# A change to a kernel

A Trainium2 kernel in Tile for eight cores. Each change is traced through the code before it is run; then its result is given, and at the end why.

## The reference

~~~python
import numpy as np
import jax
import jax.numpy as jnp
def _softmax(x, axis=-1):
    return jax.nn.softmax(x, axis=axis)
def _gelu(x):
    return jax.nn.gelu(x, approximate=True)
def _silu(x):
    return jax.nn.silu(x)
def _sigmoid(x):
    return jax.nn.sigmoid(x)
def _layernorm(x, axis=-1, eps=1e-05):
    m = jnp.mean(x, axis=axis, keepdims=True)
    v = jnp.var(x, axis=axis, keepdims=True)
    return (x - m) / jnp.sqrt(v + eps)
def _scatter_add(tgt, idx, src, axis=0):
    return tgt.at[idx].add(src)
def _segment_sum(src, seg, n):
    return jax.ops.segment_sum(src, seg, n)
kernel_name = 'mk_seq_postln_d1_jaxref_r8_7c0e26'
def setup_float32(seed: int=0):
    np.random.seed(seed)
    _w = jnp.asarray
    def _L0_attn_setup():
        import jax, jax.numpy as jnp
        import numpy as np
        B, T, D = (1, 256, 512)
        H, G = (32, 8)
        HD = D // H
        REP = H // G
        KV_DIM = 2 * HD * G
        key = jax.random.key(0)
        k0, k1, k2, k3 = jax.random.split(key, 4)
        x = jax.random.normal(k0, (B, T, D), dtype=jnp.float32)
        Wq = jax.random.normal(k1, (D, D), dtype=jnp.float32) * 0.02
        Wkv = jax.random.normal(k2, (D, KV_DIM), dtype=jnp.float32) * 0.02
        Wo = jax.random.normal(k3, (D, D), dtype=jnp.float32) * 0.02
        bo = jnp.zeros((D,), dtype=jnp.float32)
        return {'x': x, 'Wq': Wq, 'Wkv': Wkv, 'Wo': Wo, 'bo': bo}
    _L0_attn_in = _L0_attn_setup()
    def _L0_ffn_setup():
        import jax, jax.numpy as jnp
        import numpy as np
        B_, S, D_IN, D_OUT = (4, 256, 512, 512)
        N, RANK, ALPHA = (8, 16, 32)
        SCALE = ALPHA / RANK
        key = jax.random.key(0)
        kx, ka, kb, kw, kbias = jax.random.split(key, 5)
        x = jax.random.normal(kx, (B_, S, D_IN), dtype=jnp.float32)
        lora_A = jax.random.normal(ka, (N, RANK, D_IN), dtype=jnp.float32) * (1.0 / np.sqrt(D_IN))
        lora_B = jax.random.normal(kb, (N, D_OUT, RANK), dtype=jnp.float32) * (1.0 / np.sqrt(RANK))
        W = jax.random.normal(kw, (D_OUT, D_IN), dtype=jnp.float32) * (1.0 / np.sqrt(D_IN))
        bias = jax.random.normal(kbias, (D_OUT,), dtype=jnp.float32) * 0.01
        lora_weights = jnp.full((N,), 1.0 / N, dtype=jnp.float32)
        return {'x': x, 'lora_A': lora_A, 'lora_B': lora_B, 'W': W, 'bias': bias, 'lora_weights': lora_weights}
    _L0_ffn_in = _L0_ffn_setup()
    _d = {'L0_attn_x': _L0_attn_in['x'], 'L0_attn_Wq': _L0_attn_in['Wq'], 'L0_attn_Wkv': _L0_attn_in['Wkv'], 'L0_attn_Wo': _L0_attn_in['Wo'], 'L0_attn_bo': _L0_attn_in['bo'], 'L0_ffn_lora_A': _L0_ffn_in['lora_A'], 'L0_ffn_lora_B': _L0_ffn_in['lora_B'], 'L0_ffn_W': _L0_ffn_in['W'], 'L0_ffn_bias': _L0_ffn_in['bias'], 'L0_ffn_lora_weights': _L0_ffn_in['lora_weights']}
    _x0 = _d['L0_attn_x']
    _d['L0_attn_x'] = jax.random.normal(jax.random.fold_in(jax.random.key(0), 1), (1, 1024, 512), dtype=_x0.dtype)
    del _x0
    return _d
def reference_float32(L0_attn_x, L0_attn_Wq, L0_attn_Wkv, L0_attn_Wo, L0_attn_bo, L0_ffn_lora_A, L0_ffn_lora_B, L0_ffn_W, L0_ffn_bias, L0_ffn_lora_weights):
    def _L0_attn_ref(x, Wq, Wkv, Wo, bo):
        import jax, jax.numpy as jnp
        import numpy as np
        B, T, D = (1, 256, 512)
        H, G = (32, 8)
        HD = D // H
        REP = H // G
        KV_DIM = 2 * HD * G
        b, t, d = x.shape
        q = jnp.dot(x, Wq).reshape(b, t, H, HD).transpose(0, 2, 1, 3)
        kv = jnp.dot(x, Wkv).reshape(b, t, G, 2, HD).transpose(2, 3, 0, 1, 4)
        k, v = (kv[:, 0], kv[:, 1])
        k = jnp.broadcast_to(k[:, :, None], (G, b, REP, t, HD)).reshape(b, H, t, HD)
        v = jnp.broadcast_to(v[:, :, None], (G, b, REP, t, HD)).reshape(b, H, t, HD)
        scores = jnp.einsum('bhqd,bhkd->bhqk', q, k)
        causal = jnp.triu(jnp.ones((t, t), dtype=bool), 1)
        scores = jnp.where(causal[None, None], -jnp.inf, scores)
        weights = jax.nn.softmax(scores * (1.0 / HD ** 0.5), axis=-1)
        ctx = jnp.einsum('bhqk,bhkd->bhqd', weights, v)
        ctx = ctx.transpose(0, 2, 1, 3).reshape(b, t, d)
        return jnp.dot(ctx, Wo) + bo
    def _L0_ffn_ref(x, lora_A, lora_B, W, bias, lora_weights):
        import jax, jax.numpy as jnp
        import numpy as np
        B_, S, D_IN, D_OUT = (4, 256, 512, 512)
        N, RANK, ALPHA = (8, 16, 32)
        SCALE = ALPHA / RANK
        h = jnp.einsum('bsd,nrd->nbsr', x, lora_A)
        coef = (SCALE * lora_weights)[:, None, None]
        lora_out = jnp.einsum('nbsr,nor->bso', h, lora_B * coef)
        base = jnp.einsum('bsd,od->bso', x, W) + bias
        return base + lora_out
    x = L0_attn_x
    x = _layernorm(x + _L0_attn_ref(x, L0_attn_Wq, L0_attn_Wkv, L0_attn_Wo, L0_attn_bo), axis=-1)
    x = _layernorm(x + _L0_ffn_ref(x, L0_ffn_lora_A, L0_ffn_lora_B, L0_ffn_W, L0_ffn_bias, L0_ffn_lora_weights), axis=-1)
    return x
_drawn_inputs = setup_float32
def setup_float32(seed=0):
    import zlib
    import numpy as np
    out = dict(_drawn_inputs(seed))
    spreads = {'L0_attn_bo': (0.0, 0.1), 'L0_ffn_lora_weights': (0.125, 0.2)}
    factors = {'L0_attn_Wq': 8.0, 'L0_attn_Wkv': 3.362, 'L0_attn_Wo': 3.759, 'L0_ffn_bias': 8.0}
    for name, (base, spread) in spreads.items():
        noise = np.random.default_rng([zlib.crc32(name.encode()), seed]).standard_normal(out[name].shape)
        drawn = base * np.exp(spread * noise) if base else spread * noise
        out[name] = jnp.asarray(drawn.astype(out[name].dtype))
    for name, factor in factors.items():
        out[name] = (out[name] * factor).astype(out[name].dtype)
    return out
def setup_inputs():
    return {k: jnp.asarray(v).astype(jnp.bfloat16) for k, v in setup_float32(0).items()}
def reference(**inputs):
    out = reference_float32(**{k: v.astype(jnp.float32) for k, v in inputs.items()})
    return jax.tree.map(lambda v: v.astype(jnp.bfloat16), out)
~~~

## The kernel

This version passes the check below.

~~~python
import numpy as np
import ml_dtypes
import concourse.bass as bass
import concourse.tile as tile
from concourse import mybir
from concourse.libnrt import PhysicalAddress, get_dma_mask_from_physical, logical_to_physical_core_id
BF = mybir.dt.bfloat16
F32 = mybir.dt.float32
ACT = mybir.ActivationFunctionType
ALU = mybir.AluOpType
EPS = 1e-5
def input_shard_spec():
    return {}
def kernel(tc, ins, outs):
    nc = tc.nc
    x = ins["L0_attn_x"]
    wq, wkv, wo, bo = ins["L0_attn_Wq"], ins["L0_attn_Wkv"], ins["L0_attn_Wo"], ins["L0_attn_bo"]
    la, lb, w, bias, lw = (ins["L0_ffn_lora_A"], ins["L0_ffn_lora_B"], ins["L0_ffn_W"],
                           ins["L0_ffn_bias"], ins["L0_ffn_lora_weights"])
    out = outs[0]
    bf = ml_dtypes.bfloat16
    cst_np = np.zeros((128, 130), np.float32)
    cst_np[:, :128] = np.eye(128)
    cst_np[:, 128] = (np.arange(128) // 16) % 2 == 0
    cst_np[:, 129] = (np.arange(128) // 16) % 2 == 1
    cst_d = nc.inline_tensor(cst_np.astype(bf), name="cst")
    k_, i_ = np.arange(128)[:, None], np.arange(16)[None, :]
    msk_np = np.stack([(k_ <= 8 * i_ + c) for c in range(8)]).astype(np.float32)
    msk_d = nc.inline_tensor(msk_np.astype(bf), name="msk")
    with (
        tc.sbuf_pool(name="const", bufs=1) as cp,
        tc.sbuf_pool(name="xr", bufs=3) as xp,
        tc.sbuf_pool(name="pp", bufs=4) as pp,
        tc.sbuf_pool(name="wk", bufs=2) as wk,
        tc.psum_pool(name="pacc", bufs=1) as pacc,
        tc.psum_pool(name="ps", bufs=2) as psS,
        tc.psum_pool(name="pj", bufs=2) as pj,
    ):
        pid = nc.sync.partition_id()
        xs = cp.tile([128, 512], BF, name="xs")
        cst = cp.tile([128, 130], BF, name="cst")
        msk = cp.tile([128, 16], BF, name="msk")
        wq_s = cp.tile([128, 4, 512], BF, name="wq_s")
        wkv_s = cp.tile([128, 4, 256], BF, name="wkv_s")
        xa = cp.tile([128, 8, 512], BF, name="xa")
        wo_s = cp.tile([128, 4, 512], BF, name="wo_s")
        w_s = cp.tile([128, 4, 512], BF, name="w_s")
        la_s = cp.tile([128, 512], BF, name="la_s")
        lb_s = cp.tile([128, 4, 8, 16], BF, name="lb_s")
        lw_s = cp.tile([128, 8], BF, name="lw_s")
        bo_s = cp.tile([1, 512], BF, name="bo_s")
        bias_s = cp.tile([128, 512], BF, name="bias_s")
        xr = x[0].rearrange("(kb p) d -> p kb d", p=128)
        xi = x[0].rearrange("(i c) d -> i c d", c=8)
        nc.scalar.dma_start(out=cst[:], in_=cst_d[:, :])
        nc.sync.dma_start(out=xa[:, 0, :], in_=xr[:, 0, :])
        nc.sync.dma_start(out=xs[:].unsqueeze(1), in_=xi[:, bass.ds(pid, 1), :])
        nc.scalar.dma_start(out=wq_s[:], in_=wq.rearrange("(kt p) n -> p kt n", p=128))
        nc.scalar.dma_start(out=wkv_s[:], in_=wkv.rearrange("(kt p) n -> p kt n", p=128))
        nc.sync.dma_start(out=msk[:].unsqueeze(1), in_=msk_d.rearrange("c k i -> k c i")[:, bass.ds(pid, 1), :])
        nc.sync.dma_start(out=xa[:, 1, :], in_=xr[:, 1, :])
        nc.sync.dma_start(out=xa[:, 2:4, :], in_=xr[:, 2:4, :])
        nc.sync.dma_start(out=xa[:, 4:8, :], in_=xr[:, 4:8, :])
        nc.sync.dma_start(out=w_s[:], in_=w.rearrange("(kt p) n -> p kt n", p=128))
        nc.sync.dma_start(out=la_s[:], in_=la.rearrange("n r d -> (n r) d"))
        for ob in range(4):
            nc.sync.dma_start(out=lb_s[:, ob], in_=lb.rearrange("n (ob o) r -> o ob n r", o=128)[:, ob])
        nc.sync.dma_start(out=lw_s[:], in_=lw[:].unsqueeze(0).to_broadcast([128, 8]))
        wo_v = wo.rearrange("(g r d) n -> g r d n", g=8, r=4)
        for g in range(8):
            nc.sync.dma_start(out=wo_s[16 * g : 16 * g + 16], in_=wo_v[g].rearrange("r d n -> d r n"))
        nc.sync.dma_start(out=bo_s[:], in_=bo[:].unsqueeze(0))
        nc.sync.dma_start(out=bias_s[:], in_=bias[:].unsqueeze(0).to_broadcast([128, 512]))
        ident = cst[:, 0:128]
        ones = cp.tile([128, 2, 32], BF, name="ones")
        vp = cp.tile([128, 8, 8, 32], BF, name="vp")
        row1 = cp.tile([1, 128], BF, name="row1")
        negm = cp.tile([128, 128], BF, name="negm")
        nc.vector.memset(ones[:], 0.0)
        nc.vector.memset(ones[:, 0, 0:16], 1.0)
        nc.vector.memset(ones[:, 1, 16:32], 1.0)
        nc.gpsimd.memset(vp[:], 0.0)
        nc.gpsimd.memset(row1[:], 1.0)
        nc.gpsimd.memset(negm[:], -1.0 / 512)
        def transpose_block(src, name):
            ps = pj.tile([128, 4, 128], BF, name="tp", tag="pj")
            for t in range(4):
                nc.tensor.transpose(ps[:, t, :], src[:, 128 * t : 128 * t + 128], ident)
            dst = xp.tile([128, 4, 128], BF, name=name)
            nc.vector.tensor_copy(dst[:], ps[:])
            return dst
        xsT = transpose_block(xs, "xsT")
        qps = pj.tile([128, 4, 128], F32, name="qps", tag="pj")
        wq_v = wq_s[:].rearrange("p kt (g r d) -> p kt r g d", g=8, r=4)
        wqr = cp.tile([128, 4, 4, 128], BF, name="wqr")
        for r in range(4):
            nc.vector.tensor_copy(wqr[:, r].rearrange("p kt (g d) -> p kt g d", g=8), wq_v[:, :, r])
        for r in range(4):
            for t in range(4):
                nc.tensor.matmul(qps[:, r, :], lhsT=wqr[:, r, t, :], rhs=xsT[:, t, :], start=(t == 0), stop=(t == 3))
        qT = [cp.tile([128, 4, 128], BF, name=f"qT{p}") for p in range(2)]
        evod = cp.tile([128, 2], F32, name="evod")
        nc.vector.tensor_copy(evod[:], cst[:, 128:130])
        nc.scalar.activation(qT[0][:], qps[:], ACT.Copy, scale=evod[:, 0:1])
        nc.vector.tensor_scalar(qT[1][:], qps[:], evod[:, 1:2], None, op0=ALU.mult)
        kT = cp.tile([128, 8, 128], BF, name="kT")
        accV = pacc.tile([128, 4, 128], F32, name="accV")
        accL = pacc.tile([128, 4, 128], F32, name="accL")
        wk_v = wkv_s[:].rearrange("p kt (g two d) -> p kt two g d", g=8, two=2)
        wkc = cp.tile([128, 4, 128], BF, name="wkc")
        nc.vector.tensor_copy(wkc[:].rearrange("p kt (g d) -> p kt g d", g=8), wk_v[:, :, 0])
        vpv = vp[:].rearrange("p kb (j e) c -> p kb j (e c)", e=2)
        def project(kb):
            xT = transpose_block(xa[:, kb, :], "xT")
            kps = pj.tile([128, 128], F32, name="kps", tag="pj")
            for t in range(4):
                nc.tensor.matmul(kps[:], lhsT=wkc[:, t, :], rhs=xT[:, t, :], start=(t == 0), stop=(t == 3))
            nc.vector.tensor_copy(kT[:, kb, :], kps[:])
            vps = pj.tile([128, 4, 2, 16], F32, name="vps", tag="pj")
            for t in range(4):
                nc.tensor.matmul(vps[:], lhsT=xT[:, t, :], rhs=wk_v[:, t, 1], start=(t == 0), stop=(t == 3))
            for e in range(2):
                nc.vector.tensor_copy(vpv[:, kb, :, 48 * e : 48 * e + 16], vps[:, :, e, :])
        def attend(kb):
            ni = 128 - 16 * kb
            ng = 1 if kb < 4 else 2
            for b0 in range(4 // ng):
                S = psS.tile([128, 2, 512], F32, name="S")
                Sv = S[:, :, 0 : ng * 4 * ni].rearrange("p b (g r i) -> p b g r i", g=ng, r=4)
                groups = []
                for bk in range(2):
                    for gg in range(ng):
                        g = (2 * b0 + bk) if ng == 1 else 2 * (2 * b0 + bk) + gg
                        j = g // 2
                        groups.append((g, bk, gg))
                        nc.tensor.matmul(Sv[:, bk, gg], lhsT=kT[32 * j : 32 * j + 32, kb, :],
                                         rhs=qT[g % 2][32 * j : 32 * j + 32, :, 16 * kb : 128],
                                         start=True, stop=True)
                P = pp.tile([128, 2, 512], BF, name="P")
                nc.scalar.activation(P[:, :, 0 : ng * 4 * ni], S[:, :, 0 : ng * 4 * ni], ACT.Exp, scale=0.25)
                Pv = P[:, :, 0 : ng * 4 * ni].rearrange("p b (g r i) -> p b g r i", g=ng, r=4)
                Pm = P[:, :, 0 : ng * 4 * ni].rearrange("p b (gr i) -> p b gr i", i=ni)[:, :, :, 0:16]
                nc.vector.tensor_tensor(Pm, Pm, msk[:].unsqueeze(1).unsqueeze(1).to_broadcast([128, 2, 4 * ng, 16]), op=ALU.mult)
                for lhs, acc in ((0, accV), (1, accL)):
                    for g, bk, gg in groups:
                        j = g // 2
                        l = vp[:, kb, g, :] if lhs == 0 else ones[:, g % 2, :]
                        nc.tensor.matmul(acc[32 * j : 32 * j + 32, :, 16 * kb : 128], lhsT=l, rhs=Pv[:, bk, gg],
                                         start=(kb == 0 and g % 2 == 0), stop=(kb == 7 and g % 2 == 1),
                                         skip_group_check=True)
        project(0)
        attend(0)
        project(1)
        attend(1)
        project(2)
        project(3)
        attend(2)
        attend(3)
        for kb in range(4, 8):
            project(kb)
        lw2 = cp.tile([128, 8], F32, name="lw2")
        nc.gpsimd.tensor_scalar(lw2[:], lw_s[:], 2.0, None, op0=ALU.mult)
        lbs = cp.tile([128, 4, 128], BF, name="lbs")
        for ob in range(4):
            nc.gpsimd.tensor_tensor(lbs[:, ob].rearrange("p (n r) -> p n r", n=8), lb_s[:, ob],
                                    lw2[:].unsqueeze(2).to_broadcast([128, 8, 16]), op=ALU.mult)
        attend(4)
        bps = pj.tile([128, 4, 128], BF, name="bps", tag="pj")
        for ob in range(4):
            nc.tensor.transpose(bps[:, ob, :], lbs[:, ob, :], ident)
        bsT = cp.tile([128, 512], BF, name="bsT")
        nc.vector.tensor_copy(bsT[:], bps[:].rearrange("p a b -> p (a b)"))
        w1 = cp.tile([128, 4, 512], BF, name="w1")
        for t in range(4):
            wps = pj.tile([128, 512], F32, name="wps", tag="pj")
            nc.tensor.matmul(wps[:], lhsT=la_s[:, 128 * t : 128 * t + 128], rhs=bsT[:], start=True, stop=False, skip_group_check=True)
            for ob in range(4):
                nc.tensor.matmul(wps[:, 128 * ob : 128 * ob + 128], lhsT=w_s[:, ob, 128 * t : 128 * t + 128], rhs=ident,
                                 start=False, stop=False, skip_group_check=True)
            nc.tensor.matmul(wps[:, 128 * t : 128 * t + 128], lhsT=ident, rhs=ident, start=False, stop=True, skip_group_check=True)
            nc.vector.tensor_copy(w1[:, t, :], wps[:])
        cps = pj.tile([128, 512], F32, name="cps", tag="pj")
        for t in range(4):
            nc.tensor.matmul(cps[:], lhsT=negm[:], rhs=w1[:, t, :], start=(t == 0), stop=(t == 3))
        cm = cp.tile([128, 512], F32, name="cm")
        nc.vector.tensor_copy(cm[:], cps[:])
        w2 = cp.tile([128, 4, 512], BF, name="w2")
        for t in range(4):
            nc.gpsimd.tensor_tensor(w2[:, t, :], w1[:, t, :], cm[:], op=ALU.add)
        attend(5)
        attend(6)
        attend(7)
        rec = wk.tile([128, 4, 128], F32, name="rec")
        nc.vector.reciprocal(rec[:], accL[:])
        ctxT = wk.tile([128, 4, 128], BF, name="ctxT")
        nc.vector.tensor_tensor(ctxT[:], accV[:], rec[:], op=ALU.mult)
        y = pj.tile([128, 512], F32, name="y", tag="pj")
        nc.tensor.matmul(y[:], lhsT=row1[:], rhs=bo_s[:], start=True, stop=False)
        nc.tensor.matmul(y[:], lhsT=ident, rhs=xs[:], start=False, stop=False)
        for r in range(4):
            nc.tensor.matmul(y[:], lhsT=ctxT[:, r, :], rhs=wo_s[:, r, :], start=False, stop=(r == 3))
        yb = wk.tile([128, 512], BF, name="yb")
        nc.scalar.copy(yb[:], y[:])
        st = wk.tile([128, 6], F32, name="st")
        nc.vector.bn_stats(st[:], y[:])
        mv = wk.tile([128, 2], F32, name="mv")
        nc.vector.bn_aggr(mv[:], st[:])
        epst = cp.tile([128, 1], F32, name="epst")
        nc.gpsimd.memset(epst[:], EPS)
        std = wk.tile([128, 1], F32, name="std")
        nc.scalar.activation(std[:], mv[:, 1:2], ACT.Sqrt, bias=epst[:])
        eps2 = wk.tile([128, 1], F32, name="eps2")
        nc.vector.tensor_scalar(eps2[:], mv[:, 1:2], EPS, EPS, op0=ALU.add, op1=ALU.mult)
        tps = pj.tile([128, 4, 128], BF, name="tps", tag="pj")
        for t in range(4):
            nc.tensor.transpose(tps[:, t, :], yb[:, 128 * t : 128 * t + 128], ident)
        yT = wk.tile([128, 4, 128], BF, name="yT")
        nc.vector.tensor_copy(yT[:], tps[:])
        z = pj.tile([128, 512], F32, name="z", tag="pj")
        for t in range(4):
            nc.tensor.matmul(z[:], lhsT=yT[:, t, :], rhs=w2[:, t, :], start=(t == 0), stop=(t == 3))
        u = wk.tile([128, 512], F32, name="u")
        nc.vector.scalar_tensor_tensor(u[:], bias_s[:], std[:], z[:], op0=ALU.mult, op1=ALU.add)
        st2 = wk.tile([128, 6], F32, name="st2")
        nc.vector.bn_stats(st2[:], u[:])
        mv2 = wk.tile([128, 2], F32, name="mv2")
        nc.vector.bn_aggr(mv2[:], st2[:])
        sd2 = wk.tile([128, 1], F32, name="sd2")
        nc.scalar.activation(sd2[:], mv2[:, 1:2], ACT.Sqrt, bias=eps2[:])
        rs2 = wk.tile([128, 1], F32, name="rs2")
        nc.vector.reciprocal(rs2[:], sd2[:])
        mine = cp.tile([128, 512], BF, name="mine")
        nc.vector.tensor_scalar(mine[:], u[:], mv2[:, 0:1], rs2[:], op0=ALU.subtract, op1=ALU.mult)
        every = cp.tile([128, 7, 512], BF, name="every")
        nc.gpsimd.memset(every[:], 0.0)
        with tc.collective(replica_groups=[list(range(8))], shared_outs=[every[:]], sems=1) as cc:
            (recv,) = cc.sems
            for arm in tc.SwitchCoreId([mybir.EngineType.Pool]):
                rank = arm.logical % 8
                base = arm.logical - rank
                def route(r):
                    src = logical_to_physical_core_id(base + r, arm.node_id_4)
                    dst = logical_to_physical_core_id(base, arm.node_id_4)
                    return PhysicalAddress.from_phys(dst, node_id=arm.pa.node_id), get_dma_mask_from_physical(src, dst)
                if rank == 0:
                    cc.wait_entry_barrier(synchronizes=[every[:]])
                    cc.wait_inc(recv, sum(route(r)[1].bit_count() for r in range(1, 8)), acquire=[every[:]])
                else:
                    to, mask = route(rank)
                    cc.remote_dma(every[:, rank - 1, :], mine[:], remote_sem=recv, pid=to.pnc,
                                  routing_id=to.rid, dma_engine_mask=mask)
        ov = out[0].rearrange("(i c) d -> i c d", c=8)
        nc.scalar.dma_start(out=ov[:, 0, :], in_=mine[:])
        nc.sync.dma_start(out=ov[:, 1:8, :], in_=every[:])
~~~

## The check

Each version is built for the chip and then run in the instruction-level simulator with its race detector on. The run must end, and the outputs must be finite and agree with the reference within bounds. A version can fail by a data race, a semaphore race, a deadlock, NaN or inf, wrong values, a read of memory that it has not written, or a refusal by the build. The simulator fills memory that was never written with NaN and refuses most reads of bytes that still belong to an earlier tile. Tile gives a tile its slot at its first write; tiles of one tag take their slots in the order in which the code first writes them, while other ready work may be reordered; a deadlock over slots is found when the kernel is built.

## Change 1, to the kernel above

~~~diff
--- before.py
+++ after.py
@@ -1,3 +1,4 @@
+import contextlib
 import numpy as np
 import ml_dtypes
 import concourse.bass as bass
@@ -6,8 +7,11 @@
 from concourse.libnrt import PhysicalAddress, get_dma_mask_from_physical, logical_to_physical_core_id
 BF = mybir.dt.bfloat16
 F32 = mybir.dt.float32
+U32 = mybir.dt.uint32
 ACT = mybir.ActivationFunctionType
 ALU = mybir.AluOpType
+ENG = mybir.EngineType
+AX = mybir.AxisListType
 EPS = 1e-5
 def input_shard_spec():
     return {}
@@ -18,28 +22,26 @@
     la, lb, w, bias, lw = (ins["L0_ffn_lora_A"], ins["L0_ffn_lora_B"], ins["L0_ffn_W"],
                            ins["L0_ffn_bias"], ins["L0_ffn_lora_weights"])
     out = outs[0]
-    bf = ml_dtypes.bfloat16
-    cst_np = np.zeros((128, 130), np.float32)
-    cst_np[:, :128] = np.eye(128)
-    cst_np[:, 128] = (np.arange(128) // 16) % 2 == 0
-    cst_np[:, 129] = (np.arange(128) // 16) % 2 == 1
-    cst_d = nc.inline_tensor(cst_np.astype(bf), name="cst")
     k_, i_ = np.arange(128)[:, None], np.arange(16)[None, :]
-    msk_np = np.stack([(k_ <= 8 * i_ + c) for c in range(8)]).astype(np.float32)
-    msk_d = nc.inline_tensor(msk_np.astype(bf), name="msk")
+    tab_np = np.zeros((8, 128, 18), np.float32)
+    for c in range(8):
+        tab_np[c, :, :16] = k_ <= 8 * i_ + c
+        tab_np[c, :, 16] = (np.arange(128) // 16) % 2 == 0
+        tab_np[c, :, 17] = (np.arange(128) // 16) % 2 == 1
+    tab_d = nc.inline_tensor(tab_np.astype(ml_dtypes.bfloat16), name="tab")
     with (
         tc.sbuf_pool(name="const", bufs=1) as cp,
         tc.sbuf_pool(name="xr", bufs=3) as xp,
         tc.sbuf_pool(name="pp", bufs=4) as pp,
         tc.sbuf_pool(name="wk", bufs=2) as wk,
+        tc.psum_pool(name="pS", bufs=1) as pS,
         tc.psum_pool(name="pacc", bufs=1) as pacc,
-        tc.psum_pool(name="ps", bufs=2) as psS,
         tc.psum_pool(name="pj", bufs=2) as pj,
+        contextlib.ExitStack() as stack,
+        tc.manual_schedule(engines={ENG.PE, ENG.Activation, ENG.DVE, ENG.Pool, ENG.SP}),
     ):
-        pid = nc.sync.partition_id()
         xs = cp.tile([128, 512], BF, name="xs")
-        cst = cp.tile([128, 130], BF, name="cst")
-        msk = cp.tile([128, 16], BF, name="msk")
+        tab = cp.tile([128, 18], BF, name="tab")
         wq_s = cp.tile([128, 4, 512], BF, name="wq_s")
         wkv_s = cp.tile([128, 4, 256], BF, name="wkv_s")
         xa = cp.tile([128, 8, 512], BF, name="xa")
@@ -49,193 +51,259 @@
         lb_s = cp.tile([128, 4, 8, 16], BF, name="lb_s")
         lw_s = cp.tile([128, 8], BF, name="lw_s")
         bo_s = cp.tile([1, 512], BF, name="bo_s")
-        bias_s = cp.tile([128, 512], BF, name="bias_s")
+        bias_s = cp.tile([1, 512], BF, name="bias_s")
         xr = x[0].rearrange("(kb p) d -> p kb d", p=128)
         xi = x[0].rearrange("(i c) d -> i c d", c=8)
-        nc.scalar.dma_start(out=cst[:], in_=cst_d[:, :])
-        nc.sync.dma_start(out=xa[:, 0, :], in_=xr[:, 0, :])
+        nc.scalar.dma_start(out=wq_s[:], in_=wq.rearrange("(kt p) n -> p kt n", p=128))
+        nc.scalar.dma_start(out=xa[:, 0, :], in_=xr[:, 0, :])
+        nc.scalar.preload_act_table_set("natural_log_exp_and_others")
+        pid = nc.sync.partition_id()
         nc.sync.dma_start(out=xs[:].unsqueeze(1), in_=xi[:, bass.ds(pid, 1), :])
-        nc.scalar.dma_start(out=wq_s[:], in_=wq.rearrange("(kt p) n -> p kt n", p=128))
-        nc.scalar.dma_start(out=wkv_s[:], in_=wkv.rearrange("(kt p) n -> p kt n", p=128))
-        nc.sync.dma_start(out=msk[:].unsqueeze(1), in_=msk_d.rearrange("c k i -> k c i")[:, bass.ds(pid, 1), :])
+        nc.sync.dma_start(out=wkv_s[:], in_=wkv.rearrange("(kt p) n -> p kt n", p=128))
+        nc.sync.dma_start(out=tab[:].unsqueeze(1), in_=tab_d.rearrange("c k i -> k c i")[:, bass.ds(pid, 1), :])
         nc.sync.dma_start(out=xa[:, 1, :], in_=xr[:, 1, :])
         nc.sync.dma_start(out=xa[:, 2:4, :], in_=xr[:, 2:4, :])
         nc.sync.dma_start(out=xa[:, 4:8, :], in_=xr[:, 4:8, :])
         nc.sync.dma_start(out=w_s[:], in_=w.rearrange("(kt p) n -> p kt n", p=128))
+        wo_v = wo.rearrange("(g r d) n -> r g d n", g=8, r=4)
+        for r in range(4):
+            nc.sync.dma_start(out=wo_s[:, r, :], in_=wo_v[r])
         nc.sync.dma_start(out=la_s[:], in_=la.rearrange("n r d -> (n r) d"))
+        nc.sync.dma_start(out=lw_s[:], in_=lw[:].unsqueeze(0).to_broadcast([128, 8]))
         for ob in range(4):
             nc.sync.dma_start(out=lb_s[:, ob], in_=lb.rearrange("n (ob o) r -> o ob n r", o=128)[:, ob])
-        nc.sync.dma_start(out=lw_s[:], in_=lw[:].unsqueeze(0).to_broadcast([128, 8]))
-        wo_v = wo.rearrange("(g r d) n -> g r d n", g=8, r=4)
-        for g in range(8):
-            nc.sync.dma_start(out=wo_s[16 * g : 16 * g + 16], in_=wo_v[g].rearrange("r d n -> d r n"))
         nc.sync.dma_start(out=bo_s[:], in_=bo[:].unsqueeze(0))
-        nc.sync.dma_start(out=bias_s[:], in_=bias[:].unsqueeze(0).to_broadcast([128, 512]))
-        ident = cst[:, 0:128]
+        nc.sync.dma_start(out=bias_s[:], in_=bias[:].unsqueeze(0))
+        zero = cp.tile([128, 512], BF, name="zero")
         ones = cp.tile([128, 2, 32], BF, name="ones")
         vp = cp.tile([128, 8, 8, 32], BF, name="vp")
         row1 = cp.tile([1, 128], BF, name="row1")
-        negm = cp.tile([128, 128], BF, name="negm")
+        epst = cp.tile([128, 1], F32, name="epst")
+        ocol = cp.tile([128, 2], BF, name="ocol")
+        ident = cp.tile([128, 128], BF, name="ident")
+        every = [cp.tile([64, 7, 512], BF, name=f"every{h}") for h in range(2)]
+        nc.vector.memset(zero[:], 0.0)
         nc.vector.memset(ones[:], 0.0)
         nc.vector.memset(ones[:, 0, 0:16], 1.0)
         nc.vector.memset(ones[:, 1, 16:32], 1.0)
-        nc.gpsimd.memset(vp[:], 0.0)
-        nc.gpsimd.memset(row1[:], 1.0)
-        nc.gpsimd.memset(negm[:], -1.0 / 512)
-        def transpose_block(src, name):
+        nc.vector.memset(vp[:].rearrange("p a b c -> p (a b c)").bitcast(U32), 0)
+        nc.gpsimd.memset(ident[:], 1.0)
+        nc.gpsimd.affine_select(out=ident[:], in_=ident[:], compare_op=ALU.is_equal, fill=0.0, base=0,
+                                pattern=[[-1, 128]], channel_multiplier=1)
+        nc.vector.memset(row1[:], 1.0)
+        nc.vector.memset(epst[:], EPS)
+        nc.vector.memset(ocol[:, 0:1], 1.0 / 512)
+        nc.vector.memset(ocol[:, 1:2], -1.0 / 512)
+        for h in range(2):
+            nc.gpsimd.memset(every[h][:].rearrange("p a b -> p (a b)").bitcast(U32), 0)
+        S = pS.tile([128, 4, 2, 256], F32, name="S")
+        acc = [pacc.tile([128, 2, 4, 64], F32, name=f"acc{h}") for h in range(2)]
+        for _ in range(8):
+            nc.tensor.matmul(S[:, 0], lhsT=zero[:, 0:128], rhs=zero[:], start=True, stop=True)
+        xTs = {}
+        def transpose_block(key, src, evac):
             ps = pj.tile([128, 4, 128], BF, name="tp", tag="pj")
             for t in range(4):
-                nc.tensor.transpose(ps[:, t, :], src[:, 128 * t : 128 * t + 128], ident)
-            dst = xp.tile([128, 4, 128], BF, name=name)
-            nc.vector.tensor_copy(dst[:], ps[:])
-            return dst
-        xsT = transpose_block(xs, "xsT")
-        qps = pj.tile([128, 4, 128], F32, name="qps", tag="pj")
-        wq_v = wq_s[:].rearrange("p kt (g r d) -> p kt r g d", g=8, r=4)
+                nc.tensor.transpose(ps[:, t, :], src[:, 128 * t : 128 * t + 128], ident[:])
+            dst = cp.tile([128, 4, 128], BF, name="xsT") if key == "own" else xp.tile([128, 4, 128], BF, name="xT")
+            evac(dst[:], ps[:])
+            xTs[key] = dst
+        def dve_copy(o, i):
+            nc.vector.tensor_copy(o, i)
+        def act_copy(o, i):
+            nc.scalar.copy(o, i)
+        kT = cp.tile([128, 8, 128], BF, name="kT")
         wqr = cp.tile([128, 4, 4, 128], BF, name="wqr")
-        for r in range(4):
-            nc.vector.tensor_copy(wqr[:, r].rearrange("p kt (g d) -> p kt g d", g=8), wq_v[:, :, r])
-        for r in range(4):
-            for t in range(4):
-                nc.tensor.matmul(qps[:, r, :], lhsT=wqr[:, r, t, :], rhs=xsT[:, t, :], start=(t == 0), stop=(t == 3))
+        wkc = cp.tile([128, 4, 128], BF, name="wkc")
+        evod = cp.tile([128, 2], F32, name="evod")
         qT = [cp.tile([128, 4, 128], BF, name=f"qT{p}") for p in range(2)]
-        evod = cp.tile([128, 2], F32, name="evod")
-        nc.vector.tensor_copy(evod[:], cst[:, 128:130])
-        nc.scalar.activation(qT[0][:], qps[:], ACT.Copy, scale=evod[:, 0:1])
-        nc.vector.tensor_scalar(qT[1][:], qps[:], evod[:, 1:2], None, op0=ALU.mult)
-        kT = cp.tile([128, 8, 128], BF, name="kT")
-        accV = pacc.tile([128, 4, 128], F32, name="accV")
-        accL = pacc.tile([128, 4, 128], F32, name="accL")
         wk_v = wkv_s[:].rearrange("p kt (g two d) -> p kt two g d", g=8, two=2)
-        wkc = cp.tile([128, 4, 128], BF, name="wkc")
-        nc.vector.tensor_copy(wkc[:].rearrange("p kt (g d) -> p kt g d", g=8), wk_v[:, :, 0])
-        vpv = vp[:].rearrange("p kb (j e) c -> p kb j (e c)", e=2)
-        def project(kb):
-            xT = transpose_block(xa[:, kb, :], "xT")
-            kps = pj.tile([128, 128], F32, name="kps", tag="pj")
-            for t in range(4):
-                nc.tensor.matmul(kps[:], lhsT=wkc[:, t, :], rhs=xT[:, t, :], start=(t == 0), stop=(t == 3))
-            nc.vector.tensor_copy(kT[:, kb, :], kps[:])
-            vps = pj.tile([128, 4, 2, 16], F32, name="vps", tag="pj")
-            for t in range(4):
-                nc.tensor.matmul(vps[:], lhsT=xT[:, t, :], rhs=wk_v[:, t, 1], start=(t == 0), stop=(t == 3))
-            for e in range(2):
-                nc.vector.tensor_copy(vpv[:, kb, :, 48 * e : 48 * e + 16], vps[:, :, e, :])
-        def attend(kb):
-            ni = 128 - 16 * kb
-            ng = 1 if kb < 4 else 2
-            for b0 in range(4 // ng):
-                S = psS.tile([128, 2, 512], F32, name="S")
-                Sv = S[:, :, 0 : ng * 4 * ni].rearrange("p b (g r i) -> p b g r i", g=ng, r=4)
-                groups = []
-                for bk in range(2):
-                    for gg in range(ng):
-                        g = (2 * b0 + bk) if ng == 1 else 2 * (2 * b0 + bk) + gg
-                        j = g // 2
-                        groups.append((g, bk, gg))
-                        nc.tensor.matmul(Sv[:, bk, gg], lhsT=kT[32 * j : 32 * j + 32, kb, :],
-                                         rhs=qT[g % 2][32 * j : 32 * j + 32, :, 16 * kb : 128],
-                                         start=True, stop=True)
-                P = pp.tile([128, 2, 512], BF, name="P")
-                nc.scalar.activation(P[:, :, 0 : ng * 4 * ni], S[:, :, 0 : ng * 4 * ni], ACT.Exp, scale=0.25)
-                Pv = P[:, :, 0 : ng * 4 * ni].rearrange("p b (g r i) -> p b g r i", g=ng, r=4)
-                Pm = P[:, :, 0 : ng * 4 * ni].rearrange("p b (gr i) -> p b gr i", i=ni)[:, :, :, 0:16]
-                nc.vector.tensor_tensor(Pm, Pm, msk[:].unsqueeze(1).unsqueeze(1).to_broadcast([128, 2, 4 * ng, 16]), op=ALU.mult)
-                for lhs, acc in ((0, accV), (1, accL)):
-                    for g, bk, gg in groups:
-                        j = g // 2
-                        l = vp[:, kb, g, :] if lhs == 0 else ones[:, g % 2, :]
-                        nc.tensor.matmul(acc[32 * j : 32 * j + 32, :, 16 * kb : 128], lhsT=l, rhs=Pv[:, bk, gg],
-                                         start=(kb == 0 and g % 2 == 0), stop=(kb == 7 and g % 2 == 1),
-                                         skip_group_check=True)
-        project(0)
-        attend(0)
-        project(1)
-        attend(1)
-        project(2)
-        project(3)
-        attend(2)
-        attend(3)
-        for kb in range(4, 8):
-            project(kb)
+        def project_T(kb):
+            transpose_block(kb, xa[:, kb, :], dve_copy)
+        kv_ps = {}
+        def project_K(kb):
+            kv_ps[kb] = pj.tile([128, 2, 128], F32, name="kvps", tag="pj")
+            for t in range(4):
+                nc.tensor.matmul(kv_ps[kb][:, 0, :], lhsT=wkc[:, t, :], rhs=xTs[kb][:, t, :], start=(t == 0), stop=(t == 3),
+                                 skip_group_check=True)
+            nc.vector.tensor_copy(kT[:, kb, :], kv_ps[kb][:, 0, :])
+        def project_V(kb):
+            vps = kv_ps[kb][:, 1, :].rearrange("p (j e d) -> p j e d", j=4, e=2)
+            for t in range(4):
+                nc.tensor.matmul(vps, lhsT=xTs[kb][:, t, :], rhs=wk_v[:, t, 1], start=(t == 0), stop=(t == 3),
+                                 skip_group_check=True)
+            nc.vector.tensor_copy(vp[:, kb].rearrange("p (j e) (h d) -> p j (e h) d", e=2, h=2)[:, :, 0::3, :], vps)
+        def project_KV(kb):
+            project_K(kb)
+            project_V(kb)
+        def project_Q(h):
+            hs = slice(64 * h, 64 * h + 64)
+            qps = pj.tile([128, 4, 64], F32, name="qps", tag="pj")
+            for r in range(4):
+                for t in range(4):
+                    nc.tensor.matmul(qps[:, r, :], lhsT=wqr[:, t, r, :], rhs=xTs["own"][:, t, hs],
+                                     start=(t == 0), stop=(t == 3))
+            if h == 0:
+                nc.scalar.activation(qT[0][:, :, hs], qps[:], ACT.Copy, scale=evod[:, 0:1])
+            else:
+                nc.vector.tensor_scalar(qT[0][:, :, hs], qps[:], evod[:, 0:1], None, op0=ALU.mult)
+            nc.vector.tensor_scalar(qT[1][:, :, hs], qps[:], evod[:, 1:2], None, op0=ALU.mult)
+        batches = [(0, kb, e) for kb in range(4) for e in range(2)] + [(1, kb, e) for kb in range(8) for e in range(2)]
+        P_of = {}
+        def cut(n):
+            h, kb, e = batches[n]
+            lo = max(0, 16 * kb - 64 * h)
+            return h, kb, e, lo, 64 - lo
+        def scores(n):
+            h, kb, e, lo, wi = cut(n)
+            for j in range(4):
+                nc.tensor.matmul(S[:, j, n % 2, 0 : 4 * wi].rearrange("p (r i) -> p r i", r=4),
+                                 lhsT=kT[32 * j : 32 * j + 32, kb, :],
+                                 rhs=qT[e][32 * j : 32 * j + 32, :, 64 * h + lo : 64 * h + 64], start=True, stop=True)
+        def exps(n):
+            h, kb, e, lo, wi = cut(n)
+            P = P_of[n] = pp.tile([128, 4, 256], BF, name="P")
+            nc.scalar.activation(P[:, :, 0 : 4 * wi], S[:, :, n % 2, 0 : 4 * wi], ACT.Exp, scale=0.25)
+        def masks(n):
+            h, kb, e, lo, wi = cut(n)
+            if kb // 4 == h:
+                P = P_of[n][:, :, 0 : 4 * wi].rearrange("p j (r i) -> p j r i", r=4)[:, :, :, 0:16]
+                nc.vector.tensor_tensor(P, P, tab[:, 0:16].unsqueeze(1).unsqueeze(1).to_broadcast([128, 4, 4, 16]),
+                                        op=ALU.mult)
+        def weigh(n):
+            h, kb, e, lo, wi = cut(n)
+            P = P_of[n][:, :, 0 : 4 * wi].rearrange("p j (r i) -> p j r i", r=4)
+            for a in range(2):
+                for j in range(4):
+                    nc.tensor.matmul(acc[h][32 * j : 32 * j + 32, a, :, lo:64],
+                                     lhsT=vp[:, kb, 2 * j + e, :] if a == 0 else ones[:, e, :], rhs=P[:, j],
+                                     start=(kb == 0 and e == 0 and a == 0), stop=(kb == 4 * h + 3 and e == 1),
+                                     skip_group_check=True)
         lw2 = cp.tile([128, 8], F32, name="lw2")
-        nc.gpsimd.tensor_scalar(lw2[:], lw_s[:], 2.0, None, op0=ALU.mult)
         lbs = cp.tile([128, 4, 128], BF, name="lbs")
-        for ob in range(4):
-            nc.gpsimd.tensor_tensor(lbs[:, ob].rearrange("p (n r) -> p n r", n=8), lb_s[:, ob],
-                                    lw2[:].unsqueeze(2).to_broadcast([128, 8, 16]), op=ALU.mult)
-        attend(4)
-        bps = pj.tile([128, 4, 128], BF, name="bps", tag="pj")
-        for ob in range(4):
-            nc.tensor.transpose(bps[:, ob, :], lbs[:, ob, :], ident)
         bsT = cp.tile([128, 512], BF, name="bsT")
-        nc.vector.tensor_copy(bsT[:], bps[:].rearrange("p a b -> p (a b)"))
-        w1 = cp.tile([128, 4, 512], BF, name="w1")
-        for t in range(4):
+        w2 = cp.tile([128, 4, 512], BF, name="w2")
+        wsum = cp.tile([128, 4], F32, name="wsum")
+        woc = cp.tile([128, 4, 512], BF, name="woc")
+        bsum = cp.tile([1, 1], F32, name="bsum")
+        boc = cp.tile([1, 512], BF, name="boc")
+        nmr = cp.tile([1, 2, 128], BF, name="nmr")
+        scr = cp.tile([128, 4, 256], F32, name="scr")
+        def pool_weights():
+            half = 256
+            src = wo_s[:]
+            while half:
+                nc.gpsimd.tensor_tensor(scr[:, :, 0:half], src[:, :, 0:half], src[:, :, half : 2 * half], op=ALU.add)
+                src = scr[:]
+                half //= 2
+            nc.gpsimd.tensor_scalar(wsum[:], scr[:, :, 0], 1.0 / 512, None, op0=ALU.mult)
+            nc.gpsimd.tensor_scalar(lw2[:], lw_s[:], 2.0, None, op0=ALU.mult)
+            for ob in range(4):
+                nc.gpsimd.tensor_tensor(lbs[:, ob].rearrange("p (n r) -> p n r", n=8), lb_s[:, ob],
+                                        lw2[:].unsqueeze(2).to_broadcast([128, 8, 16]), op=ALU.mult)
+        def center_bo():
+            nc.vector.tensor_scalar(boc[:], bo_s[:], 1.0 / 512, 0.0, op0=ALU.mult, op1=ALU.add, accum_out=bsum[:])
+            nc.vector.tensor_scalar(boc[:], bo_s[:], bsum[:], None, op0=ALU.subtract)
+        def center_wo(r):
+            nc.vector.tensor_scalar(woc[:, r, :], wo_s[:, r, :], wsum[:, r : r + 1], None, op0=ALU.subtract)
+        def lora_T():
+            bps = pj.tile([128, 4, 128], BF, name="bps", tag="pj")
+            for ob in range(4):
+                nc.tensor.transpose(bps[:, ob, :], lbs[:, ob, :], ident[:])
+            nc.vector.tensor_copy(bsT[:], bps[:].rearrange("p a b -> p (a b)"))
+        def ffn_weight(t):
             wps = pj.tile([128, 512], F32, name="wps", tag="pj")
-            nc.tensor.matmul(wps[:], lhsT=la_s[:, 128 * t : 128 * t + 128], rhs=bsT[:], start=True, stop=False, skip_group_check=True)
+            nc.tensor.matmul(wps[:], lhsT=la_s[:, 128 * t : 128 * t + 128], rhs=bsT[:], start=True, stop=False,
+                             skip_group_check=True)
             for ob in range(4):
-                nc.tensor.matmul(wps[:, 128 * ob : 128 * ob + 128], lhsT=w_s[:, ob, 128 * t : 128 * t + 128], rhs=ident,
-                                 start=False, stop=False, skip_group_check=True)
-            nc.tensor.matmul(wps[:, 128 * t : 128 * t + 128], lhsT=ident, rhs=ident, start=False, stop=True, skip_group_check=True)
-            nc.vector.tensor_copy(w1[:, t, :], wps[:])
-        cps = pj.tile([128, 512], F32, name="cps", tag="pj")
-        for t in range(4):
-            nc.tensor.matmul(cps[:], lhsT=negm[:], rhs=w1[:, t, :], start=(t == 0), stop=(t == 3))
-        cm = cp.tile([128, 512], F32, name="cm")
-        nc.vector.tensor_copy(cm[:], cps[:])
-        w2 = cp.tile([128, 4, 512], BF, name="w2")
-        for t in range(4):
-            nc.gpsimd.tensor_tensor(w2[:, t, :], w1[:, t, :], cm[:], op=ALU.add)
-        attend(5)
-        attend(6)
-        attend(7)
-        rec = wk.tile([128, 4, 128], F32, name="rec")
-        nc.vector.reciprocal(rec[:], accL[:])
-        ctxT = wk.tile([128, 4, 128], BF, name="ctxT")
-        nc.vector.tensor_tensor(ctxT[:], accV[:], rec[:], op=ALU.mult)
-        y = pj.tile([128, 512], F32, name="y", tag="pj")
-        nc.tensor.matmul(y[:], lhsT=row1[:], rhs=bo_s[:], start=True, stop=False)
-        nc.tensor.matmul(y[:], lhsT=ident, rhs=xs[:], start=False, stop=False)
-        for r in range(4):
-            nc.tensor.matmul(y[:], lhsT=ctxT[:, r, :], rhs=wo_s[:, r, :], start=False, stop=(r == 3))
-        yb = wk.tile([128, 512], BF, name="yb")
-        nc.scalar.copy(yb[:], y[:])
-        st = wk.tile([128, 6], F32, name="st")
-        nc.vector.bn_stats(st[:], y[:])
-        mv = wk.tile([128, 2], F32, name="mv")
-        nc.vector.bn_aggr(mv[:], st[:])
-        epst = cp.tile([128, 1], F32, name="epst")
-        nc.gpsimd.memset(epst[:], EPS)
-        std = wk.tile([128, 1], F32, name="std")
-        nc.scalar.activation(std[:], mv[:, 1:2], ACT.Sqrt, bias=epst[:])
-        eps2 = wk.tile([128, 1], F32, name="eps2")
-        nc.vector.tensor_scalar(eps2[:], mv[:, 1:2], EPS, EPS, op0=ALU.add, op1=ALU.mult)
-        tps = pj.tile([128, 4, 128], BF, name="tps", tag="pj")
-        for t in range(4):
-            nc.tensor.transpose(tps[:, t, :], yb[:, 128 * t : 128 * t + 128], ident)
-        yT = wk.tile([128, 4, 128], BF, name="yT")
-        nc.vector.tensor_copy(yT[:], tps[:])
-        z = pj.tile([128, 512], F32, name="z", tag="pj")
-        for t in range(4):
-            nc.tensor.matmul(z[:], lhsT=yT[:, t, :], rhs=w2[:, t, :], start=(t == 0), stop=(t == 3))
-        u = wk.tile([128, 512], F32, name="u")
-        nc.vector.scalar_tensor_tensor(u[:], bias_s[:], std[:], z[:], op0=ALU.mult, op1=ALU.add)
-        st2 = wk.tile([128, 6], F32, name="st2")
-        nc.vector.bn_stats(st2[:], u[:])
-        mv2 = wk.tile([128, 2], F32, name="mv2")
-        nc.vector.bn_aggr(mv2[:], st2[:])
-        sd2 = wk.tile([128, 1], F32, name="sd2")
-        nc.scalar.activation(sd2[:], mv2[:, 1:2], ACT.Sqrt, bias=eps2[:])
-        rs2 = wk.tile([128, 1], F32, name="rs2")
-        nc.vector.reciprocal(rs2[:], sd2[:])
-        mine = cp.tile([128, 512], BF, name="mine")
-        nc.vector.tensor_scalar(mine[:], u[:], mv2[:, 0:1], rs2[:], op0=ALU.subtract, op1=ALU.mult)
-        every = cp.tile([128, 7, 512], BF, name="every")
-        nc.gpsimd.memset(every[:], 0.0)
-        with tc.collective(replica_groups=[list(range(8))], shared_outs=[every[:]], sems=1) as cc:
-            (recv,) = cc.sems
-            for arm in tc.SwitchCoreId([mybir.EngineType.Pool]):
+                nc.tensor.matmul(wps[:, 128 * ob : 128 * ob + 128], lhsT=w_s[:, ob, 128 * t : 128 * t + 128],
+                                 rhs=ident[:], start=False, stop=False, skip_group_check=True)
+            nc.tensor.matmul(wps[:, 128 * t : 128 * t + 128], lhsT=ident[:], rhs=ident[:], start=False, stop=True,
+                             skip_group_check=True)
+            nc.vector.tensor_copy(w2[:, t, :], wps[:])
+        def own_mean():
+            mps = pj.tile([1, 128], F32, name="mps", tag="pj")
+            for t in range(4):
+                nc.tensor.matmul(mps[:], lhsT=ocol[:, 1:2], rhs=xTs["own"][:, t, :], start=(t == 0), stop=(t == 3))
+            nc.vector.tensor_copy(nmr[:, 0, :], mps[:])
+            nc.vector.tensor_tensor(nmr[:, 1, :], mps[:], nmr[:, 0, :], op=ALU.subtract)
+        T = [dict(), dict()]
+        def normalise(h):
+            lnl = wk.tile([128, 256], F32, name="lnl")
+            rec = wk.tile([128, 256], F32, name="rec")
+            ctxT = T[h]["ctxT"] = wk.tile([128, 4, 64], BF, name="ctxT")
+            nc.scalar.activation(lnl[:], acc[h][:, 1].rearrange("p r i -> p (r i)"), ACT.Ln)
+            nc.scalar.activation(rec[:], lnl[:], ACT.Exp, scale=-1.0)
+            nc.vector.tensor_tensor(ctxT[:], acc[h][:, 0], rec[:].rearrange("p (r i) -> p r i", r=4), op=ALU.mult)
+        def y_start(h):
+            hs = slice(64 * h, 64 * h + 64)
+            yp = T[h]["yp"] = pj.tile([128, 512], F32, name="yp", tag="pj")
+            for t in range(4):
+                o = yp[:, 64 * t : 64 * t + 64]
+                nc.tensor.matmul(o, lhsT=ident[:], rhs=xTs["own"][:, t, hs], start=True, stop=False, skip_group_check=True)
+                nc.tensor.matmul(o, lhsT=boc[:, 128 * t : 128 * t + 128], rhs=row1[:, 0:64], start=False, stop=False,
+                                 skip_group_check=True)
+                for a in range(2):
+                    nc.tensor.matmul(o, lhsT=row1[:], rhs=nmr[:, a, hs], start=False, stop=False, skip_group_check=True)
+        def y_finish(h):
+            yp, ctxT = T[h]["yp"], T[h]["ctxT"]
+            for t in range(4):
+                for r in range(4):
+                    nc.tensor.matmul(yp[:, 64 * t : 64 * t + 64], lhsT=woc[:, r, 128 * t : 128 * t + 128], rhs=ctxT[:, r, :],
+                                     start=False, stop=(r == 3), skip_group_check=True)
+            yT = T[h]["yT"] = wk.tile([128, 256], BF, name="yT")
+            sq = T[h]["sq"] = wk.tile([128, 256], BF, name="sq")
+            nc.vector.tensor_copy(yT[:], yp[:, 0:256])
+            if h == 0:
+                nc.gpsimd.tensor_tensor(sq[:], yT[:], yT[:], op=ALU.mult)
+            else:
+                nc.scalar.activation(sq[:], yp[:, 0:256], ACT.Square)
+        def ffn(h):
+            yp, yT, sq = T[h]["yp"], T[h]["yT"], T[h]["sq"]
+            z = T[h]["z"] = pj.tile([64, 512], F32, name="z", tag="pj")
+            lnr = wk.tile([1, 64], F32, name="lnr")
+            stdr = wk.tile([1, 64], BF, name="stdr")
+            eps2 = T[h]["eps2"] = wk.tile([64, 1], F32, name="eps2")
+            for t in range(2):
+                nc.tensor.matmul(z[:], lhsT=yT[:, 64 * t : 64 * t + 64], rhs=w2[:, t, :], start=(t == 0), stop=False,
+                                 skip_group_check=True)
+            for t in range(4):
+                nc.tensor.matmul(yp[0:1, 256:320], lhsT=ocol[:, 0:1], rhs=sq[:, 64 * t : 64 * t + 64], start=(t == 0),
+                                 stop=(t == 3), skip_group_check=True)
+            for t in range(4):
+                nc.tensor.matmul(yp[0:64, 320:321], lhsT=sq[:, 64 * t : 64 * t + 64], rhs=ocol[:, 0:1], start=(t == 0),
+                                 stop=(t == 3), skip_group_check=True)
+            nc.scalar.activation(lnr[:], yp[0:1, 256:320], ACT.Ln, bias=epst[0:1])
+            nc.scalar.activation(stdr[:], lnr[:], ACT.Exp, scale=0.5)
+            nc.vector.tensor_scalar(eps2[:], yp[0:64, 320:321], EPS, EPS, op0=ALU.add, op1=ALU.mult)
+            for t in range(2, 4):
+                nc.tensor.matmul(z[:], lhsT=yT[:, 64 * t : 64 * t + 64], rhs=w2[:, t, :], start=False, stop=False,
+                                 skip_group_check=True)
+            nc.tensor.matmul(z[:], lhsT=stdr[:], rhs=bias_s[:], start=False, stop=True, skip_group_check=True)
+        def final_stats(h):
+            z = T[h]["z"]
+            st2 = wk.tile([64, 6], F32, name="st2")
+            mv2 = T[h]["mv2"] = wk.tile([64, 2], F32, name="mv2")
+            nc.vector.bn_stats(st2[:], z[:])
+            nc.vector.bn_aggr(mv2[:], st2[:])
+        def final(h):
+            z, mv2 = T[h]["z"], T[h]["mv2"]
+            lnv = wk.tile([64, 1], F32, name="lnv")
+            rs2 = wk.tile([64, 1], F32, name="rs2")
+            mine = T[h]["mine"] = cp.tile([64, 512], BF, name=f"mine{h}")
+            nc.scalar.activation(lnv[:], mv2[:, 1:2], ACT.Ln, bias=T[h]["eps2"][:])
+            nc.scalar.activation(rs2[:], lnv[:], ACT.Exp, scale=-0.5)
+            if h == 0:
+                nc.vector.tensor_scalar(mine[:], z[:], mv2[:, 0:1], rs2[:], op0=ALU.subtract, op1=ALU.mult)
+            else:
+                nmr2 = wk.tile([64, 1], F32, name="nmr2")
+                nc.vector.tensor_scalar(nmr2[:], mv2[:, 0:1], rs2[:], -1.0, op0=ALU.mult, op1=ALU.mult)
+                nc.scalar.activation(mine[:, 256:512], z[:, 256:512], ACT.Identity, scale=rs2[:], bias=nmr2[:])
+                nc.vector.tensor_scalar(mine[:, 0:256], z[:, 0:256], mv2[:, 0:1], rs2[:], op0=ALU.subtract, op1=ALU.mult)
+        ov = out[0].rearrange("(h i c) d -> h i c d", h=2, c=8)
+        def send(h, cc):
+            mine, got, recv = T[h]["mine"], every[h], cc.sems[h]
+            for arm in tc.SwitchCoreId([ENG.Pool]):
                 rank = arm.logical % 8
                 base = arm.logical - rank
                 def route(r):
@@ -243,12 +311,65 @@
                     dst = logical_to_physical_core_id(base, arm.node_id_4)
                     return PhysicalAddress.from_phys(dst, node_id=arm.pa.node_id), get_dma_mask_from_physical(src, dst)
                 if rank == 0:
-                    cc.wait_entry_barrier(synchronizes=[every[:]])
-                    cc.wait_inc(recv, sum(route(r)[1].bit_count() for r in range(1, 8)), acquire=[every[:]])
+                    cc.wait_entry_barrier(synchronizes=[every[0][:], every[1][:]])
+                    cc.wait_inc(recv, sum(route(r)[1].bit_count() for r in range(1, 8)), acquire=[got[:]])
                 else:
                     to, mask = route(rank)
-                    cc.remote_dma(every[:, rank - 1, :], mine[:], remote_sem=recv, pid=to.pnc,
+                    cc.remote_dma(got[:, rank - 1, :], mine[:], remote_sem=recv, pid=to.pnc,
                                   routing_id=to.rid, dma_engine_mask=mask)
-        ov = out[0].rearrange("(i c) d -> i c d", c=8)
-        nc.scalar.dma_start(out=ov[:, 0, :], in_=mine[:])
-        nc.sync.dma_start(out=ov[:, 1:8, :], in_=every[:])
+            nc.sync.dma_start(out=ov[h, :, 0, :], in_=mine[:])
+            nc.sync.dma_start(out=ov[h, :, 1:8, :], in_=got[:])
+        wq_v = wq_s[:].rearrange("p kt (g r d) -> p kt r g d", g=8, r=4)
+        for r in range(4):
+            nc.vector.tensor_copy(wqr[:, :, r].rearrange("p kt (g d) -> p kt g d", g=8), wq_v[:, :, r])
+        project_T(0)
+        transpose_block("own", xs, act_copy)
+        nc.vector.tensor_copy(wkc[:].rearrange("p kt (g d) -> p kt g d", g=8), wk_v[:, :, 0])
+        nc.vector.tensor_copy(evod[:], tab[:, 16:18])
+        project_Q(0)
+        project_K(0)
+        scores(0)
+        scores(1)
+        project_V(0)
+        project_T(1)
+        pool_weights()
+        hooks = {
+            0: [lambda: project_KV(1), lambda: project_T(2)],
+            1: [lambda: project_KV(2), lambda: project_T(3)],
+            2: [lambda: project_KV(3), lambda: project_Q(1)],
+            3: [lambda: project_T(4)],
+            4: [lambda: project_KV(4), lambda: project_T(5)],
+            5: [lambda: project_KV(5), lambda: project_T(6)],
+            6: [lambda: project_KV(6), lambda: project_T(7)],
+            7: [lambda: project_KV(7)],
+            8: [lora_T, own_mean, center_bo],
+            9: [lambda: ffn_weight(0), lambda: center_wo(0), lambda: center_wo(1)],
+            10: [lambda: ffn_weight(1), lambda: normalise(0), lambda: center_wo(2), lambda: center_wo(3)],
+            11: [lambda: ffn_weight(2)],
+            12: [lambda: ffn_weight(3)],
+            13: [lambda: y_start(0), lambda: y_finish(0)],
+            15: [lambda: ffn(0)],
+            16: [lambda: final_stats(0)],
+            17: [lambda: final(0)],
+            18: [lambda: send(0, cc)],
+        }
+        cc = stack.enter_context(
+            tc.collective(replica_groups=[list(range(8))], shared_outs=[every[0][:], every[1][:]], sems=2))
+        N = len(batches)
+        for n in range(N):
+            exps(n)
+            if 1 <= n < N - 1:
+                scores(n + 1)
+            if n >= 1:
+                weigh(n - 1)
+            for f in hooks.get(n, []):
+                f()
+            masks(n)
+        y_start(1)
+        weigh(N - 1)
+        normalise(1)
+        y_finish(1)
+        ffn(1)
+        final_stats(1)
+        final(1)
+        send(1, cc)
~~~

### Trace

1. The diff in order:
 - Tables: `cst`/`msk` become `tab` [128,18]; identity is built on GpSimd.
 - Pools: `pS` bufs=1, `pacc`, `pj` bufs=2; `manual_schedule` fixes every engine's order.
 - Loads: `wo_s` by r, `bias_s` [1,512], ACT table preload.
 - Constants: `zero`, `ocol`, `epst`, two `every` tiles; 8 warm-up matmuls into `S[:, 0]`.
 - Projections: K and V share `kvps`; Q is made per half.
 - Attention: 24 batches on one `S` tile; `acc0`, `acc1`.
 - Weights: `woc`, `boc`, `nmr` centre the first norm; `w2` is uncentred.
 - Tail per half: `normalise`, `y_start`, `y_finish`, `ffn`, `final`, `send`; the collective has two semaphores.

2. PSUM space. `S` is 4·2·256·4 = 8192 B per partition, 4 banks. Each `acc` is 2·4·64·4 = 2048 B, so 2 banks. `pj` takes 2. The total is 8 of 8.

3. Does `scores(n+1)` collide with `exps(n)`? Bank j holds both parities, `S[:, j, n % 2]`. From n=1 on `exps(n)` is traced first (`scores(1)` comes before the loop), and the matmul writes the same tile, so the same-bank pair is serialised either way. Row tiles j=0..3 write banks 0..3 respectively, which also keeps different row tiles out of one bank.

4. Are keys ready? Trips: n=0 runs `project_KV(1)`, and `scores(2)` (kb=1) comes at n=1. `scores(8)`, the first of half 1, comes at n=7, after `project_Q(1)` at n=2. `scores(16)` (kb=4) comes at n=15, after `project_KV(4)` at n=4. Last, `scores(23)` comes at n=22. `masks(n)` stands before `weigh(n)` in program order. Ready.

5. Causal cuts. h=0, kb=3: lo=48, width 16. h=1, kb=0: lo=0, width 64, no mask, since key positions up to 127 lie below query position 512. h=1, kb=7: lo=48, masked. The 16 masked columns start at i=16·kb in each masked batch, as the table expects.

6. `acc` flags. For (kb 0, e 0, a 0) each j starts its own quadrant, clearing that bank's bits there. The a=1 matmuls then find clear bits and overwrite, and later batches add. No further start touches the bank. Sums are right, and `normalise(0)` at n=10 follows `weigh(7)` at n=8.

7. V placement: `"p (j e) (h d) -> p j (e h) d"` has the merged (e h) axis of step 16 and length 4; `0::3` picks (e,h) = (0,0) and (1,1), the two 16-column homes. The rest of `vp` was zeroed as U32 by 0.

8. `pj` slots. The tail's order is `wps`(3), `yp0`, `z0`, `yp1`, `z1`. `yp1` needs `yp0` released, whose last readers are the `lnr` and `eps2` lines in `ffn(0)` at n=15. `z1` needs `z0`, last read in `final(0)` at n=17. Both precede in every engine's order. No slot cycle appears. In `project_K(0)`/`project_V(0)` no other `pj` tile is first written between.

9. Row sums on GpSimd: half=256 adds columns 0:256 and 256:512 into `scr`; then 128, and so on to half=1; half 0 stops. All operands are SBUF, legal for GpSimd. `wo_s[:, r, :]` is [128,512] while `wo_v[r]` is [8,16,512]; both hold 65536 elements in the same order. Whether the builder asks equal shapes is not printed, so this decides nothing.

10. `y_start` and bits. Question: does each of the four 64-column groups in `yp` survive until `y_finish`? The writing line is `nc.tensor.matmul(o, lhsT=ident[:], ..., start=True, stop=False, skip_group_check=True)` inside `for t in range(4)`. `yp` is [128,512] F32, exactly one bank, and the output spans 128 partitions, all four quadrants. The Trainium skill's PSUM page states that a first matmul clears the written bits over the whole 2 KiB bank on those quadrants, not only its own columns, and that a later matmul without that flag overwrites where the bit is clear.
 - t=0: columns 0:64 get x, then `boc` and the two `nmr` rows are added. Bits 0:64 are set.
 - t=1: the start clears the whole bank's bits, 0:64 among them; only 64:128 end set.
 - t=2: the bits of 64:128 are cleared too; 128:192 end set.
 - t=3: all cleared again; only 192:256 end set.
 Data stay intact, but only the last group's bits remain.

11. `y_finish` follows with `start=False` for every r. For t=0, r=0, columns 0:64 have clear bits, so `woc[:, 0, 0:128]` times `ctxT[:, 0]` replaces the residual, the output bias and the mean correction. r=1..3 then add to that. t=1 and t=2 go the same way. Only t=3 keeps its start values. No matmul between restores the bits: the one at n=14's trip, `weigh(13)`, writes `acc`, not `yp`. Thus 384 of 512 features lose x entirely. The order on the tensor engine is program order, so this holds on every schedule, in both halves.

12. Does the loss reach the output? `yT` is copied from `yp[:, 0:256]`, feeds `z` and `sq`, and x is unit-variance noise. `ffn` has no other path for x: `w2`'s identity multiplies `yT`. The normalisation then rescales wrong rows. Everything stays finite, since eps and the squares remain positive. `skip_group_check=True` on these matmuls asks for no group check.

13. Are later starts in `yp` harmful? The ones at columns 256:320 and 320:321 clear bits of finished groups; `yT` and `sq` already exist. For h=1 both ACT and DVE read `yp`, a same-bank pair that is serialised.

14. Collective: each half has its own semaphore, `cc.sems[h]`, so arrivals of half 1 cannot fill half 0's count. `wait_entry_barrier` is traced in both sends on rank 0; how a second call behaves is not shown, and nothing rests on it.

15. Forecast: the attention pipeline, slots and bank use hold as traced. The certain fault is the interleaved accumulation in `yp`: three of the four groups are overwritten in `y_finish`, giving finite but wrong outputs. The unresolved points are the `wo` DMA's shapes and the repeated barrier, each only possible.

Verdict before the run: it gives wrong values (chance of passing: 4 in 100).

### Result

The version gave wrong values.

~~~text
AssertionError: relative error 3.907796e-01 > 2e-2
assert 0.3907795598726415 < 0.02
~~~

## Why change 1 failed

Another version passed the same check. Against the failing version (the hunks that bear on the fault; 4 others are left out):

~~~diff
--- before.py
+++ after.py
@@ -240,7 +237,7 @@
             yp = T[h]["yp"] = pj.tile([128, 512], F32, name="yp", tag="pj")
             for t in range(4):
                 o = yp[:, 64 * t : 64 * t + 64]
-                nc.tensor.matmul(o, lhsT=ident[:], rhs=xTs["own"][:, t, hs], start=True, stop=False, skip_group_check=True)
+                nc.tensor.matmul(o, lhsT=ident[:], rhs=xTs["own"][:, t, hs], start=(t == 0), stop=False, skip_group_check=True)
                 nc.tensor.matmul(o, lhsT=boc[:, 128 * t : 128 * t + 128], rhs=row1[:, 0:64], start=False, stop=False,
                                  skip_group_check=True)
                 for a in range(2):
~~~

The fault is in `y_start`. Four column groups share the tile `yp`, [128,512] F32 and so one 2 KiB bank, and every t issues its `ident` matmul with `start=True`. The deciding rule comes from the Trainium skill's PSUM page: a starting matmul clears the written bits of the whole bank on every quadrant it writes, and a later matmul without the flag overwrites where the bit is clear.

The four outputs span all 128 partitions. After t=3, only columns 192:256 keep set bits. In `y_finish`, the r=0 matmul has `start=False`, so it overwrites columns 0:192 and discards x, `boc` and the `nmr` mean term there; r=1..3 then add. Three of four 128-feature blocks, 384 of 512 features, lose their residual. `yT`, `sq` and `z` inherit this. All stays finite, and the message gives relative error 0.39 against 0.02.

The repair's `start=(t == 0)` clears once; the later groups find clear bits, overwrite and keep them. That cures it. A chip would be harmed too: the page reports the clearing as measured on trn2, with no error raised. The first kernel was safe because its `y` tile had one start over all 512 columns.

The trace in hindsight. The forecast was right, by the real cause: step 10 followed the four starts and step 11 the overwrite. One detail in step 11 is false: between the starts and `y_finish`, "the one at n=14's trip, `weigh(13)`". `y_start(0)` and `y_finish(0)` are adjacent hooks of n=13, with no matmul between; only half 1 has any there, those of `weigh(N - 1)`, which write `acc[1]`. In step 12, that `yT` "feeds `z` and `sq`" holds for half 0 alone: in half 1 `sq` is squared straight from `yp`, which carries the same loss. Both conclusions stand. The other numbers recount correctly, 384 of 512 included.

The version built and ran to a comparison, so the `wo_s[:, r, :]` load was accepted, no slot deadlock arose, and the second `wait_entry_barrier` did not stop the run. Steps 9 and 14 had left the load and the barrier open. No second fault was named.

To carry over. When several accumulation groups are opened in one PSUM bank and continued later, write down which columns keep their written bits after each starting matmul; on trn2 a start clears the whole bank on the quadrants it writes.
